# A change to a kernel

A Trainium2 kernel in raw Bass. Each change is traced through the code before it is run; then its result is given, and at the end why.

## The kernel

This version passes the check below. Parts that the changes do not touch are left out, as marked.

~~~python
from contextlib import ExitStack
import concourse.bass as bass
from concourse import mybir
ALU = mybir.AluOpType
ACT = mybir.ActivationFunctionType
AX = mybir.AxisListType
F32 = mybir.dt.float32
F32R = mybir.dt.float32r
BF16 = mybir.dt.bfloat16
# ... lines 10 to 15 stand in the diff
S = 256
NT = S // P
BIG = 1e30
SHIFT_MAX = 1e29
EPS = 1e-5
STACK = 97
class Attention:
    def __init__(self, name, head_dim, causal):
        self.name = name
        self.HD = head_dim
        self.NB = P // head_dim
        self.NH = self.NB * DC
        self.causal = causal
        self.KB = 1 if causal else self.NB
        self.VD = head_dim * self.KB
        self.scale = float(head_dim) ** -0.5
        self.shift_row = 3 * head_dim
# ... lines 33 to 39 left out
        for qt in range(NT):
            key_tiles = range(qt + 1) if causal else range(NT)
            for half in range(halves):
                blocks = [halves * j + half for j in range(4)]
                for kt in key_tiles:
                    first, last = (half, kt) == (0, 0), (half, kt) == (halves - 1, key_tiles[-1])
                    self.groups.append((qt, half, blocks, kt, first, last))
        self.NG = len(self.groups)
        self.NU = 4 * self.NG
        assert self.NU == len(self.max_units)
# ... lines 50 to 71 stand in the diff
    with ExitStack() as es:
        def sb(name, shape, dt):
            return es.enter_context(nc.sbuf_tensor(f"{A.name}_{name}", shape, dt))
        def pb(name, shape, dt=F32):
            return es.enter_context(nc.psum_tensor(f"{A.name}_{name}", shape, dt))
        def sem(name):
            return es.enter_context(nc.semaphore(f"{A.name}_{name}"))
        wq = [sb(f"wq{n}", [P, DC, D], F32R) for n in range(2)]
        wkv = [sb(f"wkv{n}", [P, DC, P + VD], F32R) for n in range(2)]
        wo = [sb(f"wo{n}", [P, DC, D], F32R) for n in range(2)]
# ... lines 82 to 85 left out
        ident = sb("ident", [P, P], F32)
        ident16 = sb("ident16", [P, P], BF16)
        block_mask = sb("block_mask", [P, NB], F32)
        ones_v = sb("ones_v", [P, 2, 32], F32)
        ones_row = sb("ones_row", [1, S], F32R)
        mask_q0 = sb("mask_q0", [P, NT, S], BF16)
        mask_k0 = sb("mask_k0", [P, NT, S], BF16)
# ... lines 93 to 103 stand in the diff
        q_parts = [[sb(f"q{m}{n}", [P, DC, S], F32R) for n in range(2)] for m in range(2)]
        k_parts = [sb(f"k{n}", [P, S], F32R) for n in range(2)]
        k_blocks = [sb(f"k_blocks{m}", [P, NB, S], F32R) for m in range(2)]
        v_new = sb("v_new", [P, NT, VD], F32)
        v_use = [sb(f"v_use{m}", [P, NT, KB, 32], F32) for m in range(2)]
# ... lines 109 to 111 left out
        q_stack = sb("q_stack", [STACK, NT, NB * DC, P], F32R)
        k_stack = [sb(f"k_stack{m}", [STACK, KB, S], F32R) for m in range(2)]
        probs = sb("probs", [P, 2, 4, 512], F32)
        recip = sb("recip", [P, 512], F32)
        heads = sb("heads", [P, NT, 512], F32)
        ht = [sb(f"ht{n}", [P, NT, DC, P], F32R) for n in range(2)]
        x_res = sb("x_res", [P, NT, D], F32)
        if cross:
            src = sb("src", [P, DC, S], F32)
            mask_words = sb("mask_words", [P, 2, NT, S // 4], U32)
            pad_words = sb("pad_words", [P, S // 4], U32)
            pad_f = sb("pad_f", [P, S], F32)
            padc_words = sb("padc_words", [P, B * NT // 4], U32)
            padc_f = sb("padc_f", [P, B * NT], F32)
            mask_q = [sb(f"mask_q_of{m}", [P, NT, S], BF16) for m in range(2)]
            mask_k = [sb(f"mask_k_of{m}", [P, NT, S], BF16) for m in range(2)]
        else:
            mask_q, mask_k = [mask_q0] * 2, [mask_k0] * 2
        staged = probs[:, :, :, :].rearrange("p a b n -> p (a b n)")
        stages = [(wq, D, staged[:, 0:DC * D]), (wkv, P + VD, staged[:, DC * D:DC * (D + P + VD)]), (wo, D, staged[:, 0:DC * D])]
        stages = [(part, st.rearrange("p (c n) -> p c n", c=DC)) for part, _, st in stages]
# ... lines 133 to 136 left out
        sums_ps = pb("sums_ps", [P, 512])
        shift_rows = nc.dram_tensor(f"{A.name}_shift_rows", [NT, NH, P], F32, kind="Internal").ap()
        biases_in, masks_in, ones_in = sem("biases_in"), sem("masks_in"), sem("ones_in")
# ... lines 140 to 146 stand in the diff
        k_ready, k_hi, k_lo, kb_ready = sem("k_ready"), sem("k_hi"), sem("k_lo"), sem("kb_ready")
        v_ready, v_done = sem("v_ready"), sem("v_done")
        padf_set, mask_q_ready, mask_k_ready = sem("padf_set"), sem("mask_q_ready"), sem("mask_k_ready")
        max_ready, max_done, shift_ready, shift_t_ready, shift_t_done = (
            sem("max_ready"), sem("max_done"), sem("shift_ready"), sem("shift_t_ready"), sem("shift_t_done"))
        k_stacked, v_use_ready = sem("k_stacked"), sem("v_use_ready")
        q_stacked, shift_spilled, shift_stacked = ([sem(f"{n}{t}") for t in range(NT)] for n in ("q_stacked", "shift_spilled", "shift_stacked"))
        score_ready, exp_done, pv_done = sem("score_ready"), sem("exp_done"), sem("pv_done")
        recip_done, heads_ready, ht_hi, ht_lo = sem("recip_done"), sem("heads_ready"), sem("ht_hi"), sem("ht_lo")
        res_biased, o_ready, o_done = sem("res_biased"), sem("o_ready"), sem("o_done")
        res_loaded, stored = ([sem(f"{n}{t}") for t in range(NT)] for n in ("res_loaded", "stored"))
        block = es.enter_context(nc.Block())
        def rows(dram, i, t):
            return dram[bass.ds(i, 1), t * P:(t + 1) * P, :].rearrange("a p d -> (a p) d")
# ... lines 161 to 171 left out
        def _(sp):
            def load_weights(n, dram):
                sp.dma_start(stages[n][1], dram.rearrange("(c p) n -> p c n", p=P)).then_inc(w_in[n], 16)
            load_weights(0, w["q"])
            load_weights(1, w["kv"])
            sp.dma_start(bq[:, :], w["bq"]).then_inc(biases_in, 16)
            sp.dma_start(bk[:, :], w["bk"]).then_inc(biases_in, 16)
            sp.dma_start(bv[:, :], w["bv"].partition_broadcast(P)).then_inc(biases_in, 16)
            sp.dma_start(bo[:, :], w["bo"].partition_broadcast(P)).then_inc(biases_in, 16)
            if cross:
# ... lines 182 to 193 stand in the diff
                        sp.dma_start(q_stack[at * HD:(at + 1) * HD, t, g * DC:(g + 1) * DC, :].bitcast(F32),
                                     q_parts[par][part][g * HD:(g + 1) * HD, :, t * P:(t + 1) * P].bitcast(F32)).then_inc(q_stacked[t], 16)
            def stack_shift(m, t):
                wait(sp, shift_t_done, NT * m + t + 1)
# ... lines 198 to 205 stand in the diff
                        sp.dma_start(x_tile[:, t, :], rows(x_in, n, t)).then_inc(x_loaded, 16)
                    if cross:
                        wait(sp, src_lo, n)
                        sp.dma_start(src[:, :, :], ctx_t[bass.ds(n, 1), :, :].rearrange("a (c p) s -> p (a c) s", p=P)).then_inc(src_loaded, 16)
# ... lines 210 to 247 left out
        def _(pool):
# ... lines 249 to 258 left out
            pool.affine_select(out=block_mask[:, :], in_=block_mask[:, :], compare_op=ALU.is_ge, fill=0.0, base=HD - 1,
                               pattern=[[HD, NB]], channel_multiplier=-1).then_inc(ident_set, 1)
            if A.causal:
                pool.affine_select(out=mask_q0[:, :, :], in_=mask_q0[:, :, :], compare_op=ALU.is_ge, fill=-BIG, base=0,
# ... lines 263 to 268 stand in the diff
                    for t in range(NT):
                        wait(pool, res_loaded[t], 16 * i)
                        pool.tensor_tensor(x_res[:, t, :], x_res[:, t, :], bo[:, :], ALU.add).then_inc(res_biased, 1)
            steps(pool, step)
# ... lines 273 to 287 stand in the diff
                act.activation(xt[0][:, :, :], src[:, :, :], ACT.Copy).then_inc(src_hi, 1)
            def t_high(n, t):
                wait(act, t_ready, NT * n + t + 1)
                if cross:
# ... lines 292 to 307 left out
            def shift_copy(m, t):
                wait(act, shift_t_ready, NT * m + t + 1)
                wait(act, shift_spilled[t], 16 * m)
                act.activation(shift_t[:, t, :], proj[0][0:NH, 0:P], ACT.Copy).then_inc(shift_t_done, 1)
            def head_high(m, t):
                wait(act, heads_ready, NT * m + t + 1)
                wait(act, o_ready, NT * (m - 1) + t + 1)
# ... lines 315 to 322 stand in the diff
                    "head0": (i - 1, lambda: head_high(i - 1, 0)), "head1": (i - 2, lambda: head_high(i - 2, 1)),
                }
                for u in range(NU):
                    if has(b):
                        k = u // 4
                        half = (NG * (1 - par) + k) % 2
                        if u % 4 == 0:
                            wait(act, pv_done, NG * b + k - 1)
                        wait(act, score_ready, NU * b + u + 1)
                        act.activation(probs[:, half, u % 4, :], score_ps[u % 2][:, :], ACT.Exp, scale=A.scale).then_inc(exp_done, 1)
                    for job in A.act_plan.get(u, ()):
                        m, do = jobs[job]
                        if has(m):
                            do()
# ... lines 337 to 350 stand in the diff
                dve.memset(ones_v[:, :, :], 0.0).then_inc(consts_set, 1)
                dve.wait_ge(consts_set, 3)
                dve.memset(ones_v[:, 0, 0:HD], 1.0).then_inc(consts_set, 1)
# ... lines 354 to 362 left out
            dve.tensor_copy(ident16[:, :], ident[:, :]).then_inc(consts_set, 1)
            dve.wait_ge(consts_set, (9 if cross else 4))
            dve.wait_ge(biases_in, 64)
            def norm_stats(n):
# ... lines 367 to 388 stand in the diff
                wait(dve, src_hi, n + 1)
                dve.tensor_tensor(xt[1][:, :, :], src[:, :, :], xt[0][:, :, :].bitcast(F32), ALU.subtract).then_inc(src_lo, 1)
# ... lines 391 to 394 left out
            def q_low(n, par, half):
                wait(dve, q_hi, DC * n + 2 * half + 2)
                for c in (2 * half, 2 * half + 1):
                    dve.scalar_tensor_tensor(out=q_parts[par][1][:, c, :], in0=proj[half][:, (c % 2) * S:(c % 2 + 1) * S], scalar=bq[:, c:c + 1],
                                             in1=q_parts[par][0][:, c, :].bitcast(F32), op0=ALU.add, op1=ALU.subtract).then_inc(q_lo, 1)
            def k_low(n, par):
# ... lines 401 to 418 stand in the diff
                if A.causal:
                    dve.tensor_copy(v_use[par][:, :, 0, :], v_new[:, :, :]).then_inc(v_use_ready, 1)
                else:
# ... lines 422 to 425 left out
                    for kt in range(NT):
                        dve.tensor_scalar(mask_k[par][:, kt, :], mask_k0[:, kt, :], padc_f[:, bass.ds(m * NT + kt, 1)], None, ALU.add).then_inc(mask_k_ready, 1)
            def shifts(m, t):
                wait(dve, max_done, NU * m + (A.max_units_of_tile0 if t == 0 else NU))
# ... lines 430 to 439 stand in the diff
                wait(dve, ht_hi, NT * m + t + 1)
                dve.tensor_tensor(ht[1][:, t, :, :].rearrange("p c q -> p (c q)"), heads[:, t, :],
                                  ht[0][:, t, :, :].rearrange("p c q -> p (c q)").bitcast(F32), ALU.subtract).then_inc(ht_lo, 1)
            def out_add(m, t):
                wait(dve, o_ready, NT * m + t + 1)
                wait(dve, res_biased, NT * m + t + 1)
# ... lines 446 to 458 stand in the diff
                for u, (qt, c, blk, nb, width) in enumerate(A.max_units):
                    if has(i):
                        wait(dve, max_ready, NU * i + u + 1)
                        dve.tensor_reduce(row_max[:, qt, blk:blk + nb, c], max_ps[u % 2][:, :].rearrange("p (b k) -> p b k", b=nb),
                                          AX.X, ALU.max).then_inc(max_done, 1)
                        if u == A.max_units_of_tile0 - 1:
                            shifts(i, 0)
                        if u == NU - 1:
                            shifts(i, 1)
                    for job in A.dve_plan.get(u, ()):
                        m, do = jobs[job]
                        if has(m):
                            do()
            steps(dve, step)
        @block.tensor
        def _(pe):
# ... lines 475 to 481 stand in the diff
                return mm
# ... lines 483 to 489 stand in the diff
                wait(pe, max_done, NU * i + u - 1)
                out = max_ps[u % 2][:, :]
                pe.matmul(out, q_parts[par][0][:, c, qt * P:(qt + 1) * P], k_blocks[par][:, blk:blk + nb, 0:width], start=True, stop=False)
                pe.matmul(out, ident16[:, :], spread(mask_q[par][:, qt, 0:width], nb), start=False, stop=True).then_inc(max_ready, 1)
            def score_unit(b, par, u):
# ... lines 495 to 506 left out
                mm = pe.matmul(out, k_stack[par][:, 0 if A.causal else g, kt * P:(kt + 1) * P],
# ... lines 508 to 553 left out
            def turn(n, t):
                if cross:
                    wait(pe, (k_lo, v_done)[t], n + 1)
                else:
                    (first_in_proj0, first_in_proj1)[t](n)
                wait(pe, xn_ready, NT * n + t + 1)
                for c in range(DC):
                    mm = pe.transpose(proj[t][:, c * P:(c + 1) * P], x_tile[:, t, c * P:(c + 1) * P], ident[:, :])
                mm.then_inc(t_ready, 1)
# ... lines 563 to 571 left out
            def k_project(n):
# ... lines 573 to 577 left out
                for k in range(DC):
                    mm = three(proj[0][:, 0:S], [h[:, k, 0:P] for h in wkv], [h[:, k, :] for h in xt], k == 0, k == DC - 1)
                mm.then_inc(k_ready, 1)
            def v_project(n):
                if cross:
                    first_in_proj1(n)
                for t in range(NT):
                    for k in range(DC):
                        mm = three(proj[1][:, t * VD:(t + 1) * VD], [h[:, k, t * P:(t + 1) * P] for h in xt],
                                   [h[:, k, P:P + VD] for h in wkv], k == 0, k == DC - 1)
# ... lines 588 to 593 stand in the diff
                    "shift0": (i, lambda: shift_turn(i, 0)), "shift1": (i - 1, lambda: shift_turn(i - 1, 1)),
                    "out0": (i - 1, lambda: out_project(i - 1, 0)), "out1": (i - 2, lambda: out_project(i - 2, 1)),
                }
                for u in range(NU):
                    if has(b):
                        score_unit(b, 1 - par, u)
                    if has(i):
                        max_unit(i, par, u)
                    if u == 1 and has(i - 2):
                        pv_group(i - 2, par, NG - 1)
                    if u % 4 == 1 and u > 4 and has(b):
                        pv_group(b, 1 - par, u // 4 - 1)
                    for job in A.pe_plan.get(u, ()):
                        m, do = jobs[job]
                        if has(m):
                            do()
            steps(pe, step)
def build_ffn(nc, B, x_in, x_out, w0, b0, w1, b1):
    F = w0.shape[1]
    FC = F // P
    TOK = 512
    TT = TOK // P
# ... lines 616 to 621 stand in the diff
        def pb(name, shape, dt=F32):
# ... lines 623 to 629 stand in the diff
        bias1 = sb("bias1", [P, D], F32)
# ... lines 631 to 647 stand in the diff
        turn_ps = pb("turn_ps", [P, 2, 2 * D], F16)
# ... lines 649 to 686 stand in the diff
        def _(pool):
            pool.memset(ident[:, :], 0.0).then_inc(ident_set, 1)
# ... lines 689 to 781 stand in the diff
                        for t in range(TT):
                            for h in range(2):
# ... lines 784 to 791 stand in the diff
    x1 = nc.dram_tensor("x_after_self", a["x"].shape, F32, kind="Internal").ap()
    x2 = nc.dram_tensor("x_after_cross", a["x"].shape, F32, kind="Internal").ap()
# ... lines 794 to 833 left out
~~~

## The check

Each version is built for the chip and then run in the instruction-level simulator with its race detector on. The run must end, and the outputs must be finite and agree with the reference within bounds. A version can fail by a data race, a semaphore race, a deadlock, NaN or inf, wrong values, a read of memory that it has not written, or a refusal by the build. The simulator fills memory that was never written with NaN and refuses most reads of bytes that still belong to an earlier tile.

## Change 1, to the kernel above

~~~diff
--- before.py
+++ after.py
@@ -10,6 +10,7 @@
 F16 = mybir.dt.float16
 U32 = mybir.dt.uint32
 U8 = mybir.dt.uint8
+I32 = mybir.dt.int32
 P = 128
 D = 512
 DC = D // P
@@ -50,22 +51,38 @@
         self.groups_of_tile0 = sum(g[0] == 0 for g in self.groups)
         self.max_units_of_tile0 = sum(u[0] == 0 for u in self.max_units)
         if causal:
-            self.pe_plan = {1: ["shift1"], 3: ["out1"], 5: ["t0"], 6: ["t1"], 7: ["k"], 8: ["v", "q0"], 9: ["q1"], 10: ["shift0"], 11: ["out0"]}
-            self.act_plan = {1: ["guess"], 2: ["shift1"], 3: ["head1"], 6: ["t0"], 7: ["t1"], 8: ["k"], 9: ["head0", "q0"], 10: ["q1"], 11: ["shift0"]}
-            self.dve_plan = {0: ["stats"], 2: ["recip1", "head1", "v_use"], 3: ["apply", "out1"], 6: ["t0"], 7: ["t1", "recip0"], 8: ["k"],
-                             9: ["v", "head0", "q0"], 10: ["q1"], 11: ["out0"]}
+            self.pe_plan = {1: ["shift1"], 4: ["out1"], 5: ["t0"], 6: ["t1"], 7: ["k"], 8: ["v", "q0"], 9: ["q1"], 10: ["shift0"], 11: ["out0"]}
+            self.act_plan = {2: ["shift1"], 4: ["head1"], 6: ["t0"], 7: ["t1"], 8: ["k"], 9: ["head0", "q0"], 10: ["q1"], 11: ["shift0"]}
+            self.dve_plan = {0: ["stats"], 1: ["root"], 2: ["inv10", "apply"], 3: ["inv11", "norm1"], 4: ["head1", "v_use"], 5: ["out1"],
+                             6: ["t0", "inv00"], 7: ["t1", "inv01", "norm0"], 8: ["k", "kb0"], 9: ["v", "head0", "q0"], 10: ["q1", "kb1"], 11: ["out0"]}
         else:
-            self.pe_plan = {2: ["shift1"], 8: ["out1"], 10: ["k"], 11: ["v"], 14: ["t0"], 16: ["t1"], 18: ["q0"], 20: ["q1"], 22: ["shift0"], 26: ["out0"]}
-            self.act_plan = {1: ["src"], 3: ["shift1"], 5: ["guess"], 6: ["head1"], 11: ["k"], 15: ["t0"], 17: ["t1"], 19: ["q0"], 21: ["q1"],
-                             23: ["shift0"], 24: ["head0"]}
-            self.dve_plan = {1: ["stats"], 2: ["src"], 3: ["recip1"], 4: ["v_use"], 7: ["head1"], 8: ["apply"], 9: ["out1"], 11: ["k"], 13: ["v"],
-                             15: ["t0"], 17: ["t1"], 18: ["recip0"], 20: ["q0"], 22: ["q1"], 25: ["head0"], 28: ["out0"]}
+            self.pe_plan = {2: ["shift1"], 9: ["out1"], 10: ["k"], 11: ["v"], 14: ["t0"], 16: ["t1"], 18: ["q0"], 22: ["q1"], 24: ["shift0"], 27: ["out0"]}
+            self.act_plan = {1: ["src"], 3: ["shift1"], 7: ["head1"], 11: ["k"], 15: ["t0"], 17: ["t1"], 19: ["q0"], 23: ["q1"],
+                             24: ["head0"], 25: ["shift0"]}
+            self.dve_plan = {1: ["src"], 2: ["inv10"], 3: ["inv11"], 4: ["norm1"], 5: ["stats"], 6: ["v_use"], 7: ["root"], 8: ["head1"], 9: ["apply"],
+                             10: ["out1"], 11: ["k"], 12: ["kb0"], 13: ["v"], 14: ["kb1"], 15: ["t0"], 16: ["mask"], 17: ["t1"], 18: ["inv00"], 19: ["inv01", "norm0"],
+                             21: ["q0"], 23: ["q1"], 25: ["head0"], 28: ["out0"]}
 def wait(engine, sem, value):
     if isinstance(value, int) and value <= 0:
         return
     engine.wait_ge(sem, value)
 def spread(ap, times):
     return ap.unsqueeze(1).broadcast_to([ap.shape[0], times, ap.shape[1]])
+def inverse_root(dve, var, tiles, sem, base):
+    r, a, h = tiles
+    dve.tensor_scalar(h, var, EPS, None, ALU.add).then_inc(sem, 1)
+    wait(dve, sem, base + 1)
+    dve.tensor_scalar(a.bitcast(I32), h.bitcast(I32), 1, None, ALU.arith_shift_right).then_inc(sem, 1)
+    wait(dve, sem, base + 2)
+    dve.tensor_scalar(r.bitcast(I32), a.bitcast(I32), -1, 0x5F3759DF, ALU.mult, ALU.add)
+    dve.tensor_scalar(h, h, -0.5, None, ALU.mult).then_inc(sem, 1)
+    for k in range(3):
+        wait(dve, sem, base + 3 + 3 * k)
+        dve.tensor_tensor(a, r, r, ALU.mult).then_inc(sem, 1)
+        wait(dve, sem, base + 4 + 3 * k)
+        dve.tensor_tensor(a, a, h, ALU.mult).then_inc(sem, 1)
+        wait(dve, sem, base + 5 + 3 * k)
+        dve.scalar_tensor_tensor(out=r, in0=a, scalar=1.5, in1=r, op0=ALU.add, op1=ALU.mult).then_inc(sem, 1)
 def build_attention(nc, A, B, x_in, x_out, w, ctx_t=None, mask=None, mask_t=None, pad=None, pad_col=None):
     HD, NB, KB, VD, NH, NG, NU = A.HD, A.NB, A.KB, A.VD, A.NH, A.NG, A.NU
     cross = not A.causal
@@ -93,11 +110,8 @@
         x_tile = sb("x_tile", [P, NT, D], F32)
         stats = sb("stats", [P, NT, 6], F32)
         mv = sb("mv", [P, NT, 2], F32)
-        veps = sb("veps", [P, NT], F32)
-        lnv = sb("lnv", [P, NT], F32)
-        r0 = sb("r0", [P, NT], F32)
-        r1 = sb("r1", [P, NT], F32)
-        r2 = sb("r2", [P, NT], F32)
+        square = sb("square", [P, NT], F32)
+        half_var = sb("half_var", [P, NT], F32)
         gate = sb("gate", [P, 1], F32)
         rstd = sb("rstd", [P, NT], F32)
         xt = [sb(f"xt{n}", [P, DC, S], F32R) for n in range(2)]
@@ -140,7 +154,7 @@
         w_in, w_hi, w_lo = [sem(f"w_in{n}") for n in range(3)], sem("w_hi"), sem("w_lo")
         ident_set, masks_set, consts_set, stacks_set = sem("ident_set"), sem("masks_set"), sem("consts_set"), sem("stacks_set")
         x_loaded, src_loaded, pad_loaded = sem("x_loaded"), sem("src_loaded"), sem("pad_loaded")
-        ln_step, var_ready, ln_done, rsqrt_done, xn_ready = sem("ln_step"), sem("var_ready"), sem("ln_done"), sem("rsqrt_done"), sem("xn_ready")
+        ln_step, xn_ready = sem("ln_step"), sem("xn_ready")
         t_ready, xt_hi, xt_lo = sem("t_ready"), sem("xt_hi"), sem("xt_lo")
         src_hi, src_lo = sem("src_hi"), sem("src_lo")
         q_ready, q_hi, q_lo = sem("q_ready"), sem("q_hi"), sem("q_lo")
@@ -182,12 +196,6 @@
                 sp.dma_start(mask_words[:, 0], mask.rearrange("(t p) k -> p t k", p=P)).then_inc(masks_in, 16)
                 sp.dma_start(mask_words[:, 1], mask_t.rearrange("(t p) q -> p t q", p=P)).then_inc(masks_in, 16)
                 sp.dma_start(padc_words[:, :], pad_col).then_inc(masks_in, 16)
-            sp.wait_ge(w_lo, 1)
-            load_weights(2, w["o"])
-            sp.wait_ge(stacks_set, 4)
-            for m in range(2):
-                for g in range(KB):
-                    sp.dma_start(k_stack[m][A.shift_row:A.shift_row + 1, g, :].bitcast(F32), ones_row[0:1, :].bitcast(F32)).then_inc(ones_in, 16)
             def stack_q(m, par, t):
                 for part, at in ((0, 0), (1, 1), (0, 2)):
                     for g in range(NB):
@@ -198,8 +206,17 @@
                 sp.dma_start(shift_rows[t], shift_t[:, t, :].bitcast(F32)).then_inc(shift_spilled[t], 16)
                 wait(sp, shift_spilled[t], 16 * (m + 1))
                 sp.dma_start(q_stack[A.shift_row:A.shift_row + 1, t, 0:NH, :].bitcast(F32), shift_rows[t:t + 1]).then_inc(shift_stacked[t], 16)
+            def set_up_rest():
+                sp.wait_ge(w_lo, 1)
+                load_weights(2, w["o"])
+                sp.wait_ge(stacks_set, 5)
+                for m in range(2):
+                    for g in range(KB):
+                        sp.dma_start(k_stack[m][A.shift_row:A.shift_row + 1, g, :].bitcast(F32), ones_row[0:1, :].bitcast(F32)).then_inc(ones_in, 16)
             def step(i, par):
                 n = i + 1
+                if isinstance(i, int) and i == 0:
+                    set_up_rest()
                 if has(n):
                     wait(sp, t_ready, NT * n)
                     for t in range(NT):
@@ -263,6 +280,11 @@
                                    pattern=[[P, NT], [-1, S]], channel_multiplier=1).then_inc(masks_set, 1)
                 pool.affine_select(out=mask_k0[:, :, :], in_=mask_k0[:, :, :], compare_op=ALU.is_ge, fill=-BIG, base=0,
                                    pattern=[[-P, NT], [1, S]], channel_multiplier=-1).then_inc(masks_set, 1)
+            pool.memset(ones_row[:, :].bitcast(F32), 1.0).then_inc(stacks_set, 1)
+            for m in range(2):
+                pool.memset(k_stack[m][:, :, :].bitcast(F32), 0.0).then_inc(stacks_set, 1)
+            for t in range(NT):
+                pool.memset(q_stack[:, t, :, :].bitcast(F32), 0.0).then_inc(stacks_set, 1)
             pool.wait_ge(biases_in, 64)
             def step(i, par):
                 if has(i - 1):
@@ -273,15 +295,10 @@
         @block.scalar
         def _(act):
             for n, (part, st) in enumerate(stages):
-                act.wait_ge(w_in[n], 16)
-                act.activation(part[0][:, :, :], st, ACT.Copy).then_inc(w_hi, 1)
+                if n < 2:
+                    act.wait_ge(w_in[n], 16)
+                    act.activation(part[0][:, :, :], st, ACT.Copy).then_inc(w_hi, 1)
             act.wait_ge(biases_in, 64)
-            act.wait_ge(w_lo, 3)
-            def rsqrt_guess(n):
-                wait(act, var_ready, n + 1)
-                act.activation(lnv[:, :], veps[:, :], ACT.Ln).then_inc(ln_done, 1)
-                wait(act, ln_done, n + 1)
-                act.activation(r0[:, :], lnv[:, :], ACT.Exp, scale=-0.5).then_inc(rsqrt_done, 1)
             def src_high(n):
                 wait(act, src_loaded, 16 * (n + 1))
                 wait(act, q_ready, 2 * n)
@@ -315,8 +332,13 @@
                 act.activation(ht[0][:, t, :, :], heads[:, t, :].rearrange("p (c q) -> p c q", c=DC), ACT.Copy).then_inc(ht_hi, 1)
             def step(i, par):
                 n, b = i + 1, i - 1
+                if isinstance(i, int) and i == 0:
+                    act.wait_ge(w_in[2], 16)
+                    act.activation(wo[0][:, :, :], stages[2][1], ACT.Copy).then_inc(w_hi, 1)
+                if isinstance(i, int) and i == 1:
+                    act.wait_ge(w_lo, 3)
                 jobs = {
-                    "guess": (n, lambda: rsqrt_guess(n)), "src": (n, lambda: src_high(n)),
+                    "src": (n, lambda: src_high(n)),
                     "t0": (n, lambda: t_high(n, 0)), "t1": (n, lambda: t_high(n, 1)),
                     "q0": (n, lambda: q_high(n, 1 - par, 0)), "q1": (n, lambda: q_high(n, 1 - par, 1)), "k": (n, lambda: k_high(n)),
                     "shift0": (i, lambda: shift_copy(i, 0)), "shift1": (i - 1, lambda: shift_copy(i - 1, 1)),
@@ -337,14 +359,9 @@
             steps(act, step)
         @block.vector
         def _(dve):
-            for n, (part, st) in enumerate(stages):
+            for n, (part, st) in enumerate(stages[:2]):
                 dve.wait_ge(w_hi, n + 1)
                 dve.tensor_tensor(part[1][:, :, :], st, part[0][:, :, :].bitcast(F32), ALU.subtract).then_inc(w_lo, 1)
-                if n == 1:
-                    dve.memset(q_stack[:, :, :, :].bitcast(F32), 0.0).then_inc(stacks_set, 1)
-                    for m in range(2):
-                        dve.memset(k_stack[m][:, :, :].bitcast(F32), 0.0).then_inc(stacks_set, 1)
-                    dve.memset(ones_row[:, :].bitcast(F32), 1.0).then_inc(stacks_set, 1)
             for m in range(2):
                 dve.memset(v_use[m][:, :, :, :], 0.0).then_inc(consts_set, 1)
             if cross:
@@ -367,22 +384,15 @@
                 wait(dve, x_loaded, 16 * NT * (n + 1))
                 for t in range(NT):
                     dve.bn_stats(stats[:, t, :], x_tile[:, t, :]).then_inc(ln_step, 1)
-                wait(dve, ln_step, 8 * n + 2)
+            def norm_root(n):
+                wait(dve, ln_step, 16 * n + 2)
                 dve.memset(gate[:, :], 0.0)
                 for t in range(NT):
                     dve.bn_aggr(mv[:, t, :], stats[:, t, :]).then_inc(ln_step, 1)
-                wait(dve, ln_step, 8 * n + 4)
-                dve.tensor_scalar(veps[:, :], mv[:, :, 1], EPS, None, ALU.add).then_inc(var_ready, 1)
+                wait(dve, ln_step, 16 * n + 4)
+                inverse_root(dve, mv[:, :, 1], (rstd[:, :], square[:, :], half_var[:, :]), ln_step, 16 * n + 4)
             def norm_apply(n):
-                wait(dve, rsqrt_done, n + 1)
-                dve.tensor_tensor(r1[:, :], r0[:, :], r0[:, :], ALU.mult).then_inc(ln_step, 1)
-                wait(dve, ln_step, 8 * n + 5)
-                dve.tensor_tensor(r2[:, :], r1[:, :], veps[:, :], ALU.mult).then_inc(ln_step, 1)
-                wait(dve, ln_step, 8 * n + 6)
-                dve.tensor_scalar(r1[:, :], r2[:, :], -0.5, 1.5, ALU.mult, ALU.add).then_inc(ln_step, 1)
-                wait(dve, ln_step, 8 * n + 7)
-                dve.tensor_tensor(rstd[:, :], r1[:, :], r0[:, :], ALU.mult).then_inc(ln_step, 1)
-                wait(dve, ln_step, 8 * n + 8)
+                wait(dve, ln_step, 16 * n + 16)
                 for t in range(NT):
                     dve.tensor_scalar(x_tile[:, t, :], x_tile[:, t, :], mv[:, t, 0:1], rstd[:, t:t + 1], ALU.subtract, ALU.mult).then_inc(xn_ready, 1)
             def src_low(n):
@@ -401,18 +411,20 @@
                 wait(dve, k_hi, n + 1)
                 dve.scalar_tensor_tensor(out=k_parts[1][:, :], in0=proj[0][:, 0:S], scalar=bk[:, 0:1],
                                          in1=k_parts[0][:, :].bitcast(F32), op0=ALU.add, op1=ALU.subtract).then_inc(k_lo, 1)
+            def k_spread(n, par, part):
+                wait(dve, k_hi, n + 1)
                 wait(dve, max_ready, NU * (n - 1))
-                dve.tensor_tensor(k_blocks[par][:, :, :], spread(k_parts[0][:, :].bitcast(F32), NB),
-                                  block_mask[:, :].unsqueeze(2).broadcast_to([P, NB, S]), ALU.mult).then_inc(kb_ready, 1)
-            def v_and_mask(n, par):
+                for g in range(part * NB // 2, (part + 1) * NB // 2):
+                    dve.tensor_scalar(k_blocks[par][:, g, :], k_parts[0][:, :].bitcast(F32), block_mask[:, g:g + 1], None, ALU.mult).then_inc(kb_ready, 1)
+            def v_bias(n):
                 wait(dve, v_ready, n + 1)
                 dve.tensor_tensor(v_new[:, :, :], proj[1][:, 0:NT * VD].rearrange("p (t v) -> p t v", t=NT), spread(bv[:, :], NT), ALU.add).then_inc(v_done, 1)
-                if cross:
-                    wait(dve, pad_loaded, 16 * (n + 1))
-                    dve.tensor_scalar(pad_f[:, :], pad_words[:, :].bitcast(U8), -BIG, None, ALU.mult).then_inc(padf_set, 1)
-                    wait(dve, padf_set, n + 1)
-                    wait(dve, max_ready, NU * (n - 1))
-                    dve.tensor_tensor(mask_q[par][:, :, :], mask_q0[:, :, :], spread(pad_f[:, :], NT), ALU.add).then_inc(mask_q_ready, 1)
+            def query_mask(n, par):
+                wait(dve, pad_loaded, 16 * (n + 1))
+                dve.tensor_scalar(pad_f[:, :], pad_words[:, :].bitcast(U8), -BIG, None, ALU.mult).then_inc(padf_set, 1)
+                wait(dve, padf_set, n + 1)
+                wait(dve, max_ready, NU * (n - 1))
+                dve.tensor_tensor(mask_q[par][:, :, :], mask_q0[:, :, :], spread(pad_f[:, :], NT), ALU.add).then_inc(mask_q_ready, 1)
             def v_and_mask_for_use(m, par):
                 wait(dve, pv_done, NG * (m - 1))
                 wait(dve, v_done, m + 1)
@@ -430,10 +442,11 @@
                 wait(dve, shift_t_ready, NT * (m - 1) + t + 1)
                 dve.tensor_scalar(shift[:, t, :].rearrange("p (g c) -> p g c", c=DC), row_max[:, t, :, :], -1.0, SHIFT_MAX,
                                   ALU.mult, ALU.min).then_inc(shift_ready, 1)
+            def invert(m, t, part):
+                wait(dve, pv_done, NG * m + (A.groups_of_tile0 if t == 0 else NG))
+                dve.reciprocal(recip[:, part * 256:(part + 1) * 256], sums_ps[:, part * 256:(part + 1) * 256]).then_inc(recip_done, 1)
             def normalise(m, t):
-                wait(dve, pv_done, NG * m + (A.groups_of_tile0 if t == 0 else NG))
-                dve.reciprocal(recip[:, :], sums_ps[:, :]).then_inc(recip_done, 1)
-                wait(dve, recip_done, NT * m + t + 1)
+                wait(dve, recip_done, 2 * (NT * m + t + 1))
                 wait(dve, ht_hi, NT * (m - 1) + t + 1)
                 dve.tensor_tensor(heads[:, t, :], heads_ps[:, :], recip[:, :], ALU.mult).then_inc(heads_ready, 1)
             def head_low(m, t):
@@ -446,13 +459,18 @@
                 dve.tensor_tensor(x_res[:, t, :], proj[1][:, :], x_res[:, t, :], ALU.add).then_inc(o_done, 1)
             def step(i, par):
                 n = i + 1
+                if isinstance(i, int) and i == 0:
+                    dve.wait_ge(w_hi, 3)
+                    dve.tensor_tensor(wo[1][:, :, :], stages[2][1], wo[0][:, :, :].bitcast(F32), ALU.subtract).then_inc(w_lo, 1)
                 jobs = {
-                    "stats": (n, lambda: norm_stats(n)), "apply": (n, lambda: norm_apply(n)), "src": (n, lambda: src_low(n)),
+                    "stats": (n, lambda: norm_stats(n)), "root": (n, lambda: norm_root(n)), "apply": (n, lambda: norm_apply(n)), "src": (n, lambda: src_low(n)),
                     "t0": (n, lambda: t_low(n, 0)), "t1": (n, lambda: t_low(n, 1)),
                     "q0": (n, lambda: q_low(n, 1 - par, 0)), "q1": (n, lambda: q_low(n, 1 - par, 1)),
-                    "k": (n, lambda: k_low(n, 1 - par)), "v": (n, lambda: v_and_mask(n, 1 - par)),
+                    "k": (n, lambda: k_low(n, 1 - par)),
+                    "kb0": (n, lambda: k_spread(n, 1 - par, 0)), "kb1": (n, lambda: k_spread(n, 1 - par, 1)), "v": (n, lambda: v_bias(n)), "mask": (n, lambda: query_mask(n, 1 - par)),
                     "v_use": (i, lambda: v_and_mask_for_use(i, par)),
-                    "recip0": (i - 1, lambda: normalise(i - 1, 0)), "recip1": (i - 2, lambda: normalise(i - 2, 1)),
+                    "inv00": (i - 1, lambda: invert(i - 1, 0, 0)), "inv01": (i - 1, lambda: invert(i - 1, 0, 1)), "norm0": (i - 1, lambda: normalise(i - 1, 0)),
+                    "inv10": (i - 2, lambda: invert(i - 2, 1, 0)), "inv11": (i - 2, lambda: invert(i - 2, 1, 1)), "norm1": (i - 2, lambda: normalise(i - 2, 1)),
                     "head0": (i - 1, lambda: head_low(i - 1, 0)), "head1": (i - 2, lambda: head_low(i - 2, 1)),
                     "out0": (i - 1, lambda: out_add(i - 1, 0)), "out1": (i - 2, lambda: out_add(i - 2, 1)),
                 }
@@ -475,7 +493,7 @@
             pe.wait_ge(consts_set, (9 if cross else 4))
             if A.causal:
                 pe.wait_ge(masks_set, 2)
-            pe.wait_ge(w_lo, 3)
+            pe.wait_ge(w_lo, 2)
             def three(out, a, b, first, last):
                 for k, (x, y) in enumerate(((0, 0), (1, 0), (0, 1))):
                     mm = pe.matmul(out, a[x], b[y], start=first and k == 0, stop=last and k == 2)
@@ -483,7 +501,7 @@
             def max_unit(i, par, u):
                 qt, c, blk, nb, width = A.max_units[u]
                 if u == 0:
-                    wait(pe, kb_ready, i + 1)
+                    wait(pe, kb_ready, NB * (i + 1))
                     wait(pe, q_hi, DC * (i + 1))
                     if cross:
                         wait(pe, mask_q_ready, i + 1)
@@ -588,6 +606,8 @@
                 mm.then_inc(v_ready, 1)
             def step(i, par):
                 n, b = i + 1, i - 1
+                if isinstance(i, int) and i == 1:
+                    pe.wait_ge(w_lo, 3)
                 jobs = {
                     "t0": (n, lambda: turn(n, 0)), "t1": (n, lambda: turn(n, 1)), "k": (n, lambda: k_project(n)), "v": (n, lambda: v_project(n)),
                     "q0": (n, lambda: q_project(n, 0)), "q1": (n, lambda: q_project(n, 1)),
@@ -616,6 +636,7 @@
     N = B * S // TOK
     RING = 4
     LAG = 2
+    LN = 2 * TT + 12
     with ExitStack() as es:
         def sb(name, shape, dt):
             return es.enter_context(nc.sbuf_tensor(f"ffn_{name}", shape, dt))
@@ -623,7 +644,7 @@
             return es.enter_context(nc.psum_tensor(f"ffn_{name}", shape, dt))
         def sem(name):
             return es.enter_context(nc.semaphore(f"ffn_{name}"))
-        stage = sb("stage", [P, 2, F], F32)
+        stage = sb("stage", [P, 2, 4, 512], F32)
         w0s = [sb(f"w0{n}", [P, DC, F], F32R) for n in range(2)]
         w1s = [sb(f"w1{n}", [P, FC, D], F32R) for n in range(2)]
         bias0 = sb("bias0", [P, FC], F32)
@@ -631,17 +652,15 @@
         ident = sb("ident", [P, P], F32)
         ident16 = sb("ident16", [P, P], F16)
         x_tile = sb("x_tile", [P, TT, D], F32)
+        x_res = sb("x_res", [P, TT, D], F32)
         stats = sb("stats", [P, TT, 6], F32)
         mv = sb("mv", [P, TT, 2], F32)
-        veps = sb("veps", [P, TT], F32)
-        root = sb("root", [P, TT], F32)
-        r0 = sb("r0", [P, TT], F32)
-        r1 = sb("r1", [P, TT], F32)
-        r2 = sb("r2", [P, TT], F32)
+        square = sb("square", [P, TT], F32)
+        half_var = sb("half_var", [P, TT], F32)
+        rstd = sb("rstd", [P, TT], F32)
         gate = sb("gate", [P, 1], F32)
-        rstd = sb("rstd", [P, TT], F32)
         xn = sb("xn", [P, TT, D], F16)
-        xt = sb("xt", [P, DC, TOK], F32R)
+        xt = [sb(f"xt{m}", [P, DC, TOK], F32R) for m in range(2)]
         h16 = sb("h16", [P, 2, TOK], F16)
         hid = sb("hid", [P, RING, TOK], F32R)
         e16 = sb("e16", [P, TT, D], F16)
@@ -649,38 +668,48 @@
         up_ps = [pb(f"up{n}", [P, TOK]) for n in range(2)]
         down_ps = [pb(f"down{n}", [P, D]) for n in range(TT)]
         biases_in, w_in, w_hi, w_lo = sem("biases_in"), [sem("w_in0"), sem("w_in1")], sem("w_hi"), sem("w_lo")
-        ident_set, ident16_set, rstd_ready = sem("ident_set"), sem("ident16_set"), sem("rstd_ready")
-        x_loaded, ln_step, var_ready, root_done, xn_ready = sem("x_loaded"), sem("ln_step"), sem("var_ready"), sem("root_done"), sem("xn_ready")
+        ident_set, ident16_set = sem("ident_set"), sem("ident16_set")
+        x_loaded, res_loaded, ln_step, xn_ready = sem("x_loaded"), sem("res_loaded"), sem("ln_step"), sem("xn_ready")
         t_ready, xt_ready = sem("t_ready"), sem("xt_ready")
         up_ready, gelu_done, hid_ready, used = sem("up_ready"), sem("gelu_done"), sem("hid_ready"), sem("used")
-        down_ready, e_ready, out_ready, stored = sem("down_ready"), sem("e_ready"), sem("out_ready"), sem("stored")
+        e_ready, out_ready, stored = sem("e_ready"), sem("out_ready"), sem("stored")
         block = es.enter_context(nc.Block())
-        x_rows = x_in.rearrange("b s d -> (b s) d").rearrange("(n t p) d -> n p t d", t=TT, p=P)
-        o_rows = x_out.rearrange("b s d -> (b s) d").rearrange("(n t p) d -> n p t d", t=TT, p=P)
-        pieces = ([(w0s, c, w0[c * P:(c + 1) * P, :]) for c in range(DC)]
-                  + [(w1s, g, w1[g * 4 * P:(g + 1) * 4 * P, :]) for g in range(FC // 4)])
-        def part_of(w, k, hi):
-            return w[hi][:, k, :] if w is w0s else w[hi][:, 4 * k:4 * k + 4, :].rearrange("p g n -> p (g n)")
+        def rows(dram, i):
+            v = dram.rearrange("b s d -> (b s) d").rearrange("(n t p) d -> n p t d", t=TT, p=P)
+            return v[bass.ds(i, 1), :, :, :].rearrange("a p t d -> (a p) t d")
+        pieces = []
+        for q in range(FC // 4):
+            cols = slice(q * 512, (q + 1) * 512)
+            pieces.append((w0[:, cols].rearrange("(c p) n -> p c n", p=P), [h[:, :, cols] for h in w0s]))
+            pieces.append((w1[cols, :].rearrange("(c p) n -> p c n", p=P), [h[:, 4 * q:4 * q + 4, :] for h in w1s]))
+        split_after = {3: (2, 3), 7: (4, 5), 11: (6, 7)}
         def steps(engine, step):
-            step(0)
-            with engine.Fori(1, N) as i:
-                step(i)
+            step(0, 0)
+            with engine.Fori(1, N - 2, 2) as i:
+                step(i, 1)
+                step(i + 1, 0)
+            step(N - 1, 1)
+        def more(i):
+            return not isinstance(i, int) or i + 1 < N
         @block.sync
         def _(sp):
-            sp.dma_start(x_tile[:, :, :], x_rows[0]).then_inc(x_loaded, 16)
-            for n, (w, k, src) in enumerate(pieces):
-                wait(sp, w_lo, n - 1)
-                dst = stage[:, n % 2, :] if w is w0s else stage[:, n % 2, :].rearrange("p (g n) -> p g n", g=4)
-                sp.dma_start(dst, src if w is w0s else src.rearrange("(g p) n -> p g n", p=P)).then_inc(w_in[n % 2], 16)
+            sp.dma_start(x_tile[:, :, :], rows(x_in, 0)).then_inc(x_loaded, 16)
             sp.dma_start(bias0[:, :], b0).then_inc(biases_in, 16)
             sp.dma_start(bias1[:, :], b1.partition_broadcast(P)).then_inc(biases_in, 16)
-            def step(i):
-                if not isinstance(i, int):
-                    sp.wait_ge(stored, 16 * i)
-                    sp.dma_start(x_tile[:, :, :], x_rows[bass.ds(i, 1), :, :, :].rearrange("a p t d -> (a p) t d")).then_inc(x_loaded, 16)
+            for n, (src, _) in enumerate(pieces):
+                if n == 4:
+                    sp.wait_ge(xn_ready, TT)
+                    sp.dma_start(x_tile[:, :, :], rows(x_in, 1)).then_inc(x_loaded, 16)
+                wait(sp, w_lo, n - 1)
+                sp.dma_start(stage[:, n % 2], src).then_inc(w_in[n % 2], 16)
+            def step(i, par):
+                if more(i) and not (isinstance(i, int) and i == 0):
+                    wait(sp, xn_ready, TT * (i + 1))
+                    sp.dma_start(x_tile[:, :, :], rows(x_in, i + 1)).then_inc(x_loaded, 16)
+                wait(sp, stored, 16 * i)
+                sp.dma_start(x_res[:, :, :], rows(x_in, i)).then_inc(res_loaded, 16)
                 wait(sp, out_ready, TT * (i + 1))
-                dst = o_rows[0] if isinstance(i, int) else o_rows[bass.ds(i, 1), :, :, :].rearrange("a p t d -> (a p) t d")
-                sp.dma_start(dst, x_tile[:, :, :]).then_inc(stored, 16)
+                sp.dma_start(rows(x_out, i), x_res[:, :, :]).then_inc(stored, 16)
             steps(sp, step)
             sp.wait_ge(stored, 16 * N)
         @block.gpsimd
@@ -689,93 +718,113 @@
             pool.wait_ge(ident_set, 1)
             pool.affine_select(out=ident[:, :], in_=ident[:, :], compare_op=ALU.not_equal, fill=1.0, base=0,
                                pattern=[[-1, P]], channel_multiplier=1).then_inc(ident_set, 1)
-            def step(i):
+            def step(i, par):
+                wait(pool, res_loaded, 16 * (i + 1))
                 for t in range(TT):
                     wait(pool, e_ready, TT * i + t + 1)
-                    pool.tensor_tensor(x_tile[:, t, :], x_tile[:, t, :], e16[:, t, :], ALU.add).then_inc(out_ready, 1)
+                    pool.tensor_tensor(x_res[:, t, :], x_res[:, t, :], e16[:, t, :], ALU.add).then_inc(out_ready, 1)
             steps(pool, step)
         @block.scalar
         def _(act):
-            for n, (w, k, _) in enumerate(pieces):
+            def split(n):
                 act.wait_ge(w_in[n % 2], 16 * (n // 2 + 1))
-                act.activation(part_of(w, k, 0), stage[:, n % 2, :], ACT.Copy).then_inc(w_hi, 1)
+                act.activation(pieces[n][1][0], stage[:, n % 2], ACT.Copy).then_inc(w_hi, 1)
+            def turned(n, par, t):
+                wait(act, t_ready, TT * n + t + 1)
+                act.activation(xt[par][:, :, t * P:(t + 1) * P], turn_ps[:, t % 2, 0:D].rearrange("p (c q) -> p c q", c=DC), ACT.Copy).then_inc(xt_ready, 1)
+            split(0)
+            for t in range(TT):
+                turned(0, 0, t)
+            split(1)
             act.wait_ge(biases_in, 32)
-            def step(i):
-                wait(act, var_ready, i + 1)
-                act.activation(root[:, :], veps[:, :], ACT.Sqrt).then_inc(root_done, 1)
-                for t in range(TT):
-                    wait(act, t_ready, TT * i + t + 1)
-                    act.activation(xt[:, :, t * P:(t + 1) * P], turn_ps[:, t % 2, 0:D].rearrange("p (c q) -> p c q", c=DC), ACT.Copy).then_inc(xt_ready, 1)
+            def step(i, par):
                 for f in range(FC):
                     wait(act, up_ready, FC * i + f + 1)
                     wait(act, hid_ready, FC * i + f - 1)
                     act.activation(h16[:, f % 2, :], up_ps[f % 2][:, :], ACT.Gelu, bias=bias0[:, f:f + 1]).then_inc(gelu_done, 1)
+                    if isinstance(i, int) and i == 0:
+                        for n in split_after.get(f, ()):
+                            split(n)
+                    if more(i) and 9 <= f < 9 + TT:
+                        turned(i + 1, 1 - par, f - 9)
             steps(act, step)
         @block.vector
         def _(dve):
-            for n, (w, k, _) in enumerate(pieces):
+            def split(n):
                 dve.wait_ge(w_hi, n + 1)
-                dve.tensor_tensor(part_of(w, k, 1), stage[:, n % 2, :], part_of(w, k, 0).bitcast(F32), ALU.subtract).then_inc(w_lo, 1)
-            dve.wait_ge(ident_set, 2)
-            dve.tensor_copy(ident16[:, :], ident[:, :]).then_inc(ident16_set, 1)
-            dve.wait_ge(biases_in, 32)
-            def step(i):
-                wait(dve, x_loaded, 16 * (i + 1))
-                for t in range(TT):
-                    dve.bn_stats(stats[:, t, :], x_tile[:, t, :]).then_inc(ln_step, 1)
-                base = i * (2 * TT + 4)
-                wait(dve, ln_step, base + TT)
+                dve.tensor_tensor(pieces[n][1][1], stage[:, n % 2], pieces[n][1][0].bitcast(F32), ALU.subtract).then_inc(w_lo, 1)
+            def norm_stats(n, t):
+                if t == 0:
+                    wait(dve, x_loaded, 16 * (n + 1))
+                dve.bn_stats(stats[:, t, :], x_tile[:, t, :]).then_inc(ln_step, 1)
+            def norm_root(n):
+                wait(dve, ln_step, LN * n + TT)
                 dve.memset(gate[:, :], 0.0)
                 for t in range(TT):
                     dve.bn_aggr(mv[:, t, :], stats[:, t, :]).then_inc(ln_step, 1)
-                base = base + 2 * TT
-                wait(dve, ln_step, base)
-                dve.tensor_scalar(veps[:, :], mv[:, :, 1], EPS, None, ALU.add).then_inc(var_ready, 1)
-                wait(dve, root_done, i + 1)
-                dve.reciprocal(r0[:, :], root[:, :]).then_inc(ln_step, 1)
-                wait(dve, ln_step, base + 1)
-                dve.tensor_tensor(r1[:, :], r0[:, :], r0[:, :], ALU.mult).then_inc(ln_step, 1)
-                wait(dve, ln_step, base + 2)
-                dve.tensor_tensor(r2[:, :], r1[:, :], veps[:, :], ALU.mult).then_inc(ln_step, 1)
-                wait(dve, ln_step, base + 3)
-                dve.tensor_scalar(r1[:, :], r2[:, :], -0.5, 1.5, ALU.mult, ALU.add).then_inc(ln_step, 1)
-                wait(dve, ln_step, base + 4)
-                dve.tensor_tensor(rstd[:, :], r1[:, :], r0[:, :], ALU.mult).then_inc(rstd_ready, 1)
-                wait(dve, rstd_ready, i + 1)
-                wait(dve, t_ready, TT * i)
+                wait(dve, ln_step, LN * n + 2 * TT)
+                inverse_root(dve, mv[:, :, 1], (rstd[:, :], square[:, :], half_var[:, :]), ln_step, LN * n + 2 * TT)
+            def norm_apply(n):
+                wait(dve, ln_step, LN * (n + 1))
+                wait(dve, t_ready, TT * n)
                 for t in range(TT):
                     dve.tensor_scalar(xn[:, t, :], x_tile[:, t, :], mv[:, t, 0:1], rstd[:, t:t + 1], ALU.subtract, ALU.mult).then_inc(xn_ready, 1)
+            dve.wait_ge(ident_set, 2)
+            dve.tensor_copy(ident16[:, :], ident[:, :]).then_inc(ident16_set, 1)
+            for t in range(TT):
+                norm_stats(0, t)
+            norm_root(0)
+            norm_apply(0)
+            split(0)
+            split(1)
+            dve.wait_ge(biases_in, 32)
+            def step(i, par):
                 for f in range(FC):
                     wait(dve, gelu_done, FC * i + f + 1)
                     wait(dve, used, FC * i + f - RING + 1)
                     dve.tensor_copy(hid[:, f % RING, :], h16[:, f % 2, :]).then_inc(hid_ready, 1)
+                    if isinstance(i, int) and i == 0:
+                        for n in split_after.get(f, ()):
+                            split(n)
+                    if more(i):
+                        if 1 <= f < 1 + TT:
+                            norm_stats(i + 1, f - 1)
+                        if f == 5:
+                            norm_root(i + 1)
+                        if f == 6:
+                            norm_apply(i + 1)
                 wait(dve, out_ready, TT * i)
+                wait(dve, used, FC * (i + 1))
                 for t in range(TT):
-                    wait(dve, down_ready, i + 1)
                     dve.tensor_tensor(e16[:, t, :], down_ps[t][:, :], bias1[:, :], ALU.add).then_inc(e_ready, 1)
             steps(dve, step)
         @block.tensor
         def _(pe):
+            def turn(n, t):
+                wait(pe, xn_ready, TT * n + t + 1)
+                wait(pe, xt_ready, TT * n + t - 1)
+                for c in range(DC):
+                    mm = pe.transpose(turn_ps[:, t % 2, c * P:(c + 1) * P], xn[:, t, c * P:(c + 1) * P], ident16[:, :])
+                mm.then_inc(t_ready, 1)
             pe.wait_ge(ident16_set, 1)
-            pe.wait_ge(w_lo, len(pieces))
-            def step(i):
-                for t in range(TT):
-                    wait(pe, xn_ready, TT * i + t + 1)
-                    wait(pe, xt_ready, TT * i + t - 1)
-                    for c in range(DC):
-                        mm = pe.transpose(turn_ps[:, t % 2, c * P:(c + 1) * P], xn[:, t, c * P:(c + 1) * P], ident16[:, :])
-                    mm.then_inc(t_ready, 1)
+            for t in range(TT):
+                turn(0, t)
+            def step(i, par):
                 wait(pe, xt_ready, TT * (i + 1))
                 for f in range(FC + LAG):
                     if f < FC:
+                        if isinstance(i, int) and i == 0 and f % 4 == 0:
+                            pe.wait_ge(w_lo, f // 2 + 1)
                         wait(pe, gelu_done, FC * i + f - 1)
                         for k in range(DC):
                             for h in range(2):
-                                mm = pe.matmul(up_ps[f % 2][:, :], w0s[h][:, k, f * P:(f + 1) * P], xt[:, k, :],
+                                mm = pe.matmul(up_ps[f % 2][:, :], w0s[h][:, k, f * P:(f + 1) * P], xt[par][:, k, :],
                                                start=(k == 0 and h == 0), stop=(k == DC - 1 and h == 1))
                         mm.then_inc(up_ready, 1)
                     g = f - LAG
                     if g >= 0:
+                        if isinstance(i, int) and i == 0 and g % 4 == 0:
+                            pe.wait_ge(w_lo, g // 2 + 2)
                         wait(pe, hid_ready, FC * i + g + 1)
                         if g == 0:
                             wait(pe, e_ready, TT * i)
@@ -784,8 +833,8 @@
                                 mm = pe.matmul(down_ps[t][:, :], hid[:, g % RING, t * P:(t + 1) * P], w1s[h][:, g, :],
                                                start=(g == 0 and h == 0), stop=(g == FC - 1 and h == 1))
                         mm.then_inc(used, 1)
-                wait(pe, used, FC * (i + 1))
-                pe.nop().then_inc(down_ready, 1)
+                    if more(i) and 8 <= f < 8 + TT:
+                        turn(i + 1, f - 8)
             steps(pe, step)
 def build(nc, a, out):
     B = a["x"].shape[0]
~~~

### Trace

**Step 1. Hunks in order.**
- I32 is added, the job plans are rewritten and `inverse_root` is new.
- veps, lnv and r0 to r2 give way to `square` and `half_var`; three semaphores go.
- SP moves the `wo` load and the `ones_in` DMAs into `set_up_rest` at step 0. `stacks_set` goes from 4 to 5.
- Pool now zeroes k_stack and q_stack and fills ones_row.
- ACT drops the Ln/Exp guess and splits `wo` at step 0. DVE does likewise.
- DVE splits up the norm, k_blocks (`kb_ready`, NB per step), the query mask and the reciprocal (`recip_done`, 2 per tile).
- PE waits `w_lo` 2, then 3 at i == 1.
- FFN: new stage shape, `x_res`, two `xt`, paired steps, interleaved weight splits, and `down_ready` removed.

**Step 2. `inverse_root` counts.** The increments are h (+1), shift (+1), the h scaling (+1) and 3 × 3, so 12. With NT = 2, `ln_step` gains 2 + 2 + 12 = 16 per n. The waits are 16n+2, 16n+4, base 16n+4, and 16n+16 in `norm_apply`. The FFN has TT = 4: 4 + 4 + 12 = 20 = `2 * TT + 12`. The counts agree.

**Step 3. Is r ordered?** `dve.tensor_scalar(r.bitcast(I32), ...)` has no increment. The next operation, `dve.tensor_scalar(h, h, -0.5 ...)`, carries the one to base+3, and the first `a = r * r` waits for base+3. VectorE is a strict FIFO in the Trainium skill's PSUM page, so r precedes the signalling instruction on one in-order pipeline. The skill's VectorE page also says that an intervening DVE operation removes the stale same-engine read. Both protections are present.

**Step 4. Numbers.** The shift runs on raw bits. The multiply-add runs in fp32, so integers near 1.6e9 round by at most about 64. That disturbs only the last bits of the guess. Three Newton steps, r·(1.5 − 0.5·v·r²), leave fp32 accuracy. All tiles are [P, NT] or [P, TT] in SBUF with 4-byte types. `mv[:, :, 1]` is written by bn_aggr and waited on.

**Step 5. The alias of stage 2 and probs.** Stage 2 reuses `staged[:, 0:DC * D]`, read earlier for stage 0. `sp.wait_ge(w_lo, 1)` comes after DVE's read, which itself waited `w_hi` 1. The Exp writes probs only for has(b), b = i−1, so first at i = 1. ACT waits `w_lo` 3 there, which follows DVE's read of stage 2. PE first reads wo in `out0` with m = i−1, at i = 1, behind its own `w_lo` 3. The `steps` body is left out; that i = 1 is a peeled integer is suggested by has(i−2), which must be false there.

**Step 6. Deadlock at step 0?** DVE waits `w_hi` 3, ACT waits `w_in[2]`, and SP waits `w_lo` 1 and `stacks_set` 5. Pool gives 1 + 2 + 2 = 5 before its step loop. DVE's `w_lo` 1 comes before any step. PE's preamble, lines 475 to 481, waits only `w_lo` 2 at the end and has no `ones_in`. No cycle appears. The stacking calls in lines 210 to 247 are left out; k_stack is double-buffered with scores one step later, which fits stacking for m = i, first at step 0 behind `set_up_rest`.

**Step 7. `kb_ready`.** With NB = 4, part 0 covers g = 0, 1 and part 1 covers 2, 3, giving 4 increments; `max_unit` waits `NB * (i + 1)`. Can the next `k_high(n)` overwrite k_parts early? It needs `k_ready`, from PE's k_project(n) at u = 7 or 10 of step n−1. PE passed max_unit(n−1, u = 0), with the full `kb_ready` wait, before that. That order closes it.

**Step 8. `recip_done`.** Each tile gives 2, and the wait is 2·(NT·m+t+1): 2, 4, 6. The order is norm1 of m = i−2, then inv00 of i−1, which is right. PE's wait before rewriting sums_ps is in left-out lines. Rewriting heads_ps already needs `heads_ready`, which would cover both reads.

**Step 9. Plans, causal (NU = 12).** PE at u needs the DVE reduction u−2.
- norm1 (DVE 3), head1 (ACT 4), head1 (DVE 4), out1 (PE 4, after its max unit), out1 (DVE 5), then t1 (PE 6).
- Group 0 runs at PE 5, inv00 at DVE 6, norm0 at DVE 7, and group 1 at PE 9.

No job needs a later one.

Cross (NU = 32):
- norm1 DVE 4, head1 ACT 7 and DVE 8, out1 PE 9 and DVE 10, v PE 11.
- Group 3 at PE 17, inv00 and norm0 at DVE 18 and 19, group 4 at PE 21.
- q0 DVE 21, shift0 PE 24 and ACT 25; head0 ACT 24 and DVE 25, out0 PE 27.

All run forward.

**Step 10. FFN loop bounds.** The old `Fori(1, N)` followed step 0, so the end is exclusive. `Fori(1, N - 2, 2)` for N = 8 gives i = 1, 3, 5, covering 1 to 6; step 7 follows with par 1. An even N is needed; B is not printed.

**Step 11. FFN weights at step 0.** There are eight pieces. Pieces 0 and 1 are split before step 0.
- PE at f = 0, 4, 8, 12 waits `w_lo` 1, 3, 5, 7; at g = 0, 4, 8, 12 it waits 2, 4, 6, 8.
- Splits 2 and 3 follow f = 3, 4 and 5 follow f = 7, 6 and 7 follow f = 11, before the PE waits at f = 4, 8 and 12.
- SP loads piece n after `w_lo` n−1, so stage[n % 2] is free and only one DMA per `w_in` is in flight.

Does DVE's stats wait at f = 1 (x_loaded 32) block? SP issues x 1 at n == 4, needing only `w_lo` 2 for piece 3 and `xn_ready` 4. Both come before DVE's step 0.

**Step 12. FFN turns.** norm_apply(i+1) follows f = 6 on DVE; PE turns follow f = 8 to 11; ACT copies follow f = 9 to 12. PE's turn at f = 10 waits for ACT's first copy, which follows gelu 9, and `up_ready` 10 is already given. Turn t waits `TT * n + t - 1`: for t = 0 that covers tile n−1's t = 2 in the same slot. `xt[1 - par]` was last read by step i−1's matmuls, before the `up_ready` that ACT passed. The buffer is free.

**Step 13. FFN tail.** `used` FC·(i+1) comes from the last matmul itself. The skill's TensorE page says matmuls complete in program order, so all four down banks are done; it is stronger than the removed nop. `x_res` is reloaded after `stored` 16·i, and Pool waits `res_loaded`. x_tile is reloaded only after `xn_ready`.

**Step 14. Space.** FFN SBUF: weights 128 KiB, stage 16, xt 16, x_tile 8, x_res 8, hid 8, xn 4, e16 4, h16 2, bias1 2, identities and small ones about 1. This comes to about 197 of 208 KiB. PSUM is 2 + 2 + 4 = 8 banks.

**Step 15. Weighing.** No fault was found. The riskiest new access is the Exp write over stage 2 in probs, closed by `act.wait_ge(w_lo, 3)` at i == 1. Remaining doubt lies in left-out waits and in integer immediates. A pass is forecast.

Verdict before the run: it passes the check (chance of passing: 77 in 100).

### Result

The version passed the check.

## Why change 1 passed

A near version deadlocked:

~~~text
DeadlockException: Deadlock detected!
simulate(): machine quiescent with 12 timeline(s) still parked — deadlock:
  Core 0: DVE waits for SP, SP waits for DVE.
  The program has branches, so an instruction said to be still to come may never run.
  Core 0: DVE is stuck at I-9766 (BNStats, kernel.py:756): ffn_x_loaded (Sem229) is 16 and must be >= 32. SP I-9237 (DMACopy, kernel.py:705) would add 16, but comes 4 instructions after I-9229, where SP is stuck; 2 more instructions would add to it.
[cut]
~~~

From that version to this one:

~~~diff
--- before.py
+++ after.py
@@ -698,8 +698,11 @@
             sp.dma_start(bias1[:, :], b1.partition_broadcast(P)).then_inc(biases_in, 16)
             for n, (src, _) in enumerate(pieces):
+                if n == 4:
+                    sp.wait_ge(xn_ready, TT)
+                    sp.dma_start(x_tile[:, :, :], rows(x_in, 1)).then_inc(x_loaded, 16)
                 wait(sp, w_lo, n - 1)
                 sp.dma_start(stage[:, n % 2], src).then_inc(w_in[n % 2], 16)
             def step(i, par):
-                if more(i):
+                if more(i) and not (isinstance(i, int) and i == 0):
                     wait(sp, xn_ready, TT * (i + 1))
                     sp.dma_start(x_tile[:, :, :], rows(x_in, i + 1)).then_inc(x_loaded, 16)
~~~

The place most easily broken is the FFN's step 0, where SP and DVE feed each other. Only pieces 0 and 1 are split before it, so `w_lo` is 2. `split_after` puts split 2 after f = 3, but DVE already asks for tile 1 at f = 1: `norm_stats(i + 1, f - 1)` waits `x_loaded` 32.

SP's `wait(sp, w_lo, n - 1)` asks for 3 at n = 4. In the near version tile 1's load stood behind the whole piece loop, so SP waited for a split that DVE reaches only after that load. The message shows DVE at BNStats with `ffn_x_loaded` 16, needing 32, and SP's adding DMACopy I-9237 four instructions past the stuck I-9229. What I-9229 waits for is cut; by the code it is piece 4's `w_lo` wait, which asks for 3 while `w_lo` is 2, and four piece loads, 4 to 7, remain there.

Here `if n == 4:` issues tile 1 before that wait. It needs `sp.wait_ge(xn_ready, TT)`, which DVE's `norm_apply(0)` meets before step 0 and which also shows that x_tile's old rows have been read. The guard `not (isinstance(i, int) and i == 0)` stops a second load of tile 1. The deciding rule comes from the code: each engine meets its waits in program order. The chip was not run.

The trace in hindsight. The forecast was right. Step 11 decided it: it asked whether the stats wait at f = 1 blocks, and closed it with the load at n == 4, which needs `w_lo` 2 for piece 3 and `xn_ready` 4. One step is partly false: step 13 calls the new `used` wait stronger than the removed nop, but that nop stood behind `wait(pe, used, FC * (i + 1))`, so `down_ready` gave the same guarantee.

Step 15 ranked another access as riskiest; the near version broke at the one in step 11. Step 4's "The shift runs on raw bits" is unsupported: the Trainium skill lists, of the shifts, only logical ones as exact in raw-bit mode. Steps 5, 6 and 8 leaned on left-out lines, and step 10 on an unprinted B. The result settles, for the simulator only, the doubts about left-out waits, integer immediates and the loop bounds at the tested size.

To carry over. When setup work is interleaved into a loop's first step, list for each engine the waits in program order, and check that a load the consumer needs early is not queued behind a wait that the same consumer satisfies later.
